# A change to a kernel

A Trainium2 kernel in raw Bass for eight cores. Each change is traced through the code before it is run; then its result is given, and at the end why.

## The inputs

From the reference program:

~~~python
kernel_name = 'mk_recurrent_d1_jaxref_4096_94b1a7'
def setup_inputs(seed: int = 0):
    np.random.seed(seed)
    _w = jnp.asarray
    def _L0_attn_setup():
        import jax, jax.numpy as jnp
        import numpy as np
        N_HEADS = 32
        N_KV_HEADS = 16
        N_EMBD = 4096
        HEAD_DIM = N_EMBD // N_HEADS
        GROUPS = N_HEADS // N_KV_HEADS
        KV_DIM = N_KV_HEADS * HEAD_DIM
        SCALE = 1.0 / np.sqrt(np.float32(N_HEADS))
        key = jax.random.key(seed)
        ks = jax.random.split(key, 4)
        B, T, C = (1, 2048, N_EMBD)
        s = 1.0 / np.sqrt(np.float32(C))
        return {'x': jax.random.normal(ks[0], (B, T, C), dtype=jnp.float32), 'Wq': jax.random.normal(ks[1], (C, C), dtype=jnp.float32) * s, 'bq': jnp.zeros((C,), dtype=jnp.float32), 'Wk': jax.random.normal(ks[2], (KV_DIM, C), dtype=jnp.float32) * s, 'bk': jnp.zeros((KV_DIM,), dtype=jnp.float32), 'Wv': jax.random.normal(ks[3], (KV_DIM, C), dtype=jnp.float32) * s, 'bv': jnp.zeros((KV_DIM,), dtype=jnp.float32)}
    _L0_attn_in = _L0_attn_setup()
    def _L0_ffn_setup():
        import jax, jax.numpy as jnp
        import numpy as np
        R = 16
        ALPHA = 32
        SCALING = ALPHA / R
        E = 8
        TOP_K = 2
        key = jax.random.key(seed)
        ks = jax.random.split(key, 5)
        B, S, D = (4, 2048, 4096)
        x = jax.random.normal(ks[0], (B, S, D), dtype=jnp.float32)
        base_W = jax.random.normal(ks[1], (D, D), dtype=jnp.float32) * 0.02
        router_W = jax.random.normal(ks[2], (E, D), dtype=jnp.float32) * 0.02
        lora_A = jax.random.normal(ks[3], (E, D, R), dtype=jnp.float32) * 0.02
        lora_B = jax.random.normal(ks[4], (E, R, D), dtype=jnp.float32) * 0.02
        return {'x': x, 'base_W': base_W, 'router_W': router_W, 'lora_A': lora_A, 'lora_B': lora_B}
    _L0_ffn_in = _L0_ffn_setup()
    _d = {
        "L0_attn_x": _L0_attn_in["x"],
        "L0_attn_Wq": _L0_attn_in["Wq"],
        "L0_attn_bq": _L0_attn_in["bq"],
        "L0_attn_Wk": _L0_attn_in["Wk"],
        "L0_attn_bk": _L0_attn_in["bk"],
        "L0_attn_Wv": _L0_attn_in["Wv"],
        "L0_attn_bv": _L0_attn_in["bv"],
        "L0_ffn_base_W": _L0_ffn_in["base_W"],
        "L0_ffn_router_W": _L0_ffn_in["router_W"],
        "L0_ffn_lora_A": _L0_ffn_in["lora_A"],
        "L0_ffn_lora_B": _L0_ffn_in["lora_B"],
    }
    _x0 = _d["L0_attn_x"]
    _d["L0_attn_x"] = jax.random.normal(jax.random.fold_in(jax.random.key(seed), 1), (4, 2048, 4096), dtype=_x0.dtype)
    del _x0
    return _d
~~~

## The kernel

This version passes the check below. Parts that the changes do not touch are left out, as marked.

~~~python
import numpy as np
import ml_dtypes
import concourse.bass as bass
import concourse.mybir as mybir
from concourse.bass_utils import run_bass_kernel_spmd
from contextlib import ExitStack
F32 = mybir.dt.float32
BF16 = mybir.dt.bfloat16
AF = mybir.ActivationFunctionType
ALU = mybir.AluOpType
AX = mybir.AxisListType
T = 2048
C = 4096
NCH = 32
NH = 8
# ... lines 16 to 79 stand in the diff
    for ts in range(4):
# ... lines 81 to 101 stand in the diff
    wkqv = nc.dram_tensor("wkqv", [33, 128, 4096], F32, kind="ExternalInput")
    wf = nc.dram_tensor("wf", [NH, 128, 8192], F32, kind="ExternalInput")
    lBi = nc.dram_tensor("lBi", [NH, 128, 256], F32, kind="ExternalInput")
    rti = nc.dram_tensor("rti", [128, 256], F32, kind="ExternalInput")
    bqi = nc.dram_tensor("bqi", [128, 16], F32, kind="ExternalInput")
    bki = nc.dram_tensor("bki", [128, 8], F32, kind="ExternalInput")
    bvi = nc.dram_tensor("bvi", [128, 8], F32, kind="ExternalInput")
    idbi = nc.dram_tensor("idbi", [128, 128], BF16, kind="ExternalInput")
    idfi = nc.dram_tensor("idfi", [8, 8], F32, kind="ExternalInput")
    maski = nc.dram_tensor("maski", [128, 128], BF16, kind="ExternalInput")
# ... lines 112 to 118 stand in the diff
        wr = [en(nc.sbuf_tensor("wr%d" % r, [128, 4096], BF16)) for r in range(2)]
        wfs = en(nc.sbuf_tensor("wfs", [128, 8192], BF16))
# ... lines 121 to 152 stand in the diff
        kp, ex = gt[:, 256:384], gt[:, 384:512]
        m1, m2 = gt[:, 512:528], gt[:, 528:544]
# ... lines 155 to 170 stand in the diff
                  + ["out_st%d" % n for n in range(G)]):
            sem[n] = en(nc.semaphore(n))
        def ring_no(tile):
            kind, i = tile[0], tile[1]
# ... lines 175 to 185 stand in the diff
                    w, n = wfs[:, 4096 * tile[3]:4096 * (tile[3] + 1)], 0
                    insem = sem["wf_in%d" % tile[3]]
                else:
                    n = ring_no(tile) // 2
# ... lines 190 to 197 stand in the diff
                    m = nc.tensor.matmul(dst[:, :], w[:, 128 * ch:128 * ch + 128], xn[:, ts, ch, :],
                                         start=(ch == 0), stop=(ch == NCH - 1))
                if k == 3:
                    m.then_inc(sem["pj_mm"], 1)
            def base_piece(tile, k):
                _, i, m = tile
# ... lines 204 to 227 stand in the diff
                    E.wait_ge(sem["ln_row"], 6 * (ts - 1) + 3)
                E.wait_ge(sem["xin%d" % (4 * ts + e // 2)], 16)
                for c in range(4):
                    nc.tensor.matmul(sums[32 * c:32 * c + 32, :], ones[:, :], xn[:, ts, 4 * e + c, :],
                                     start=(e == 0), stop=(e == 7))
                E.wait_ge(sem["sq_done"], n + 1)
                for c in range(4):
                    m = nc.tensor.matmul(sqs[32 * c:32 * c + 32, :], ones[:, :], sqb[n % 2][:, c, :],
                                         start=(e == 0), stop=(e == 7))
                m.then_inc(sem["sq_used"], 1)
# ... lines 238 to 245 stand in the diff
                for ch in range(NCH):
                    if ts == 0 and ch % 16 == 0:
                        E.wait_ge(sem["la_in%d" % (ch // 16)], 16)
                    w = lA[ch // 16][:, 128 * (ch % 16):128 * (ch % 16) + 128]
                    m = nc.tensor.matmul(S[:, block(ts)], w, xn[:, ts, ch, :], start=(ch == 0), stop=(ch == NCH - 1))
                m.then_inc(sem["mid_mm"], 1)
            E.wait_ge(sem["konst_set"], 3)
            for e in range(8):
                statistics(0, e)
            means(0)
            for ts in range(4):
                for n, tile in enumerate([("K", 0, ts), ("V", 0, ts)]):
                    for k in range(4):
                        proj_piece(tile, k)
                        if ts < 3:
                            statistics(ts + 1, 4 * n + k)
                    if tile == ("K", 0, 3):
                        E.wait_ge(sem["cast_in"], 16)
                        for ch in range(NCH):
                            for t4 in range(4):
                                m = nc.tensor.matmul(Ob[32 * t4:32 * t4 + 8, :], rt[:, 8 * ch:8 * ch + 8], xn[:, t4, ch, :],
                                                     start=(ch == 0), stop=(ch == NCH - 1))
# ... lines 268 to 274 stand in the diff
                for k in range(4):
# ... lines 276 to 345 stand in the diff
                nc.vector.tensor_copy(p32[0], sums).then_inc(sem["p32_v"], 1)
                E.wait_ge(sem["mean_mm"], ts + 1)
                nc.vector.tensor_copy(m32, sums).then_inc(sem["ln_row"], 1)
                E.wait_ge(sem["ln_row"], r0 + 1)
                nc.vector.tensor_mul(v32, m32, m32).then_inc(sem["ln_row"], 1)
                E.wait_ge(sem["ln_row"], r0 + 2)
                nc.vector.tensor_sub(v32, sqs, v32).then_inc(sem["ln_row"], 1)
                E.wait_ge(sem["ln_row"], r0 + 3)
                nc.vector.tensor_scalar(v32, v32, 0.0, None, ALU.max).then_inc(sem["ln_row"], 1)
                E.wait_ge(sem["ln_act"], 2 * ts + 2)
                nc.vector.tensor_copy(rb, r32).then_inc(sem["ln_row"], 1)
                nc.vector.scalar_tensor_tensor(mb, m32, -1.0, r32, ALU.mult, ALU.mult).then_inc(sem["ln_row"], 1)
                E.wait_ge(sem["ln_row"], r0 + 6)
                for q in range(8):
                    xq = xn[:, ts, 4 * q:4 * q + 4, :]
                    n = 16 * ts + 2 * q
                    nc.vector.tensor_mul(xq, xq, rb.unsqueeze(1).to_broadcast([128, 4, 512])).then_inc(sem["xn_op"], 1)
                    E.wait_ge(sem["xn_op"], n + 1)
                    nc.vector.tensor_add(xq, xq, mb.unsqueeze(1).to_broadcast([128, 4, 512])).then_inc(sem["xn_op"], 1)
                    if ts == 0 and q == 0:
# ... lines 366 to 379 stand in the diff
            E.wait_ge(sem["gate_v"], 1)
            nc.vector.tensor_sub(l03, lgn3, m1.unsqueeze(2).to_broadcast([128, 16, 8])).then_inc(sem["gate_v"], 1)
            E.wait_ge(sem["gate_v"], 2)
            nc.vector.tensor_scalar(kp, l0, 0.0, None, ALU.is_ge).then_inc(sem["gate_v"], 1)
            E.wait_ge(sem["gate_v"], 3)
            nc.vector.scalar_tensor_tensor(kp, kp, NEG, l0, ALU.mult, ALU.add).then_inc(sem["gate_v"], 1)
            E.wait_ge(sem["gate_v"], 4)
            nc.vector.tensor_reduce(m2, kp3, AX.X, ALU.max).then_inc(sem["gate_v"], 1)
            E.wait_ge(sem["gate_v"], 5)
            nc.vector.tensor_tensor(kp3, l03, m2.unsqueeze(2).to_broadcast([128, 16, 8]), ALU.is_ge).then_inc(sem["gate_v"], 1)
            E.wait_ge(sem["gate_s"], 2)
            nc.vector.tensor_scalar(iv, te, 0.5, 0.5, ALU.mult, ALU.add).then_inc(sem["gate_v"], 1)
            E.wait_ge(sem["gate_v"], 7)
            nc.vector.reciprocal(iv, iv).then_inc(sem["gate_v"], 1)
            nc.vector.tensor_mul(ex, ex, kp).then_inc(sem["gate_v"], 1)
            E.wait_ge(sem["gate_v"], 9)
            nc.vector.tensor_mul(kp3, ex3, iv.unsqueeze(2).to_broadcast([128, 16, 8])).then_inc(sem["g_done"], 1)
# ... lines 397 to 443 stand in the diff
                kind, i, ts = tile[0:3]
                src = pj[BANK[tile]]
# ... lines 446 to 466 stand in the diff
                E.wait_ge(sem["xin%d" % (n // 2)], 16)
                if n >= 2:
                    E.wait_ge(sem["sq_used"], n - 1)
                nc.scalar.activation(sqb[n % 2], xn[:, ts, 4 * e:4 * e + 4, :], AF.Square).then_inc(sem["sq_done"], 1)
            def partials(ts):
                E.wait_ge(sem["sq_used"], 8 * ts + 8)
                nc.scalar.activation(p32[1], sqs, AF.Identity).then_inc(sem["p32_s"], 1)
            def inverse_root(ts):
                E.wait_ge(sem["ln_row"], 6 * ts + 4)
                nc.scalar.activation(v32, v32, AF.Ln, bias=konst[:, 0:1]).then_inc(sem["ln_act"], 1)
                E.wait_ge(sem["ln_act"], 2 * ts + 1)
                nc.scalar.activation(r32, v32, AF.Exp, scale=-0.5).then_inc(sem["ln_act"], 1)
            for e in range(8):
                squares(0, e)
            E.wait_ge(sem["konst_set"], 3)
            partials(0)
            inverse_root(0)
            for ts in range(4):
# ... lines 485 to 489 left out
                if ts == 0:
                    E.wait_ge(sem["konst_set"], 5)
                evict(("K", 0, ts))
                if ts < 3:
                    for e in range(5, 8):
                        squares(ts + 1, e)
                    partials(ts + 1)
                evict(("V", 0, ts))
                if ts < 3:
                    inverse_root(ts + 1)
                else:
                    E.wait_ge(sem["gate_v"], 5)
                    nc.scalar.activation(ex, l0, AF.Exp).then_inc(sem["gate_s"], 1)
# ... lines 503 to 530 stand in the diff
            def load_ring(n, group):
                E.dma_start(wr[n % 2][:, :], wkqv[group, :, :]).then_inc(sem["wr_in%d" % (n % 2)], 16)
            def load_base(i):
                for h in range(2):
                    E.dma_start(wfs[:, 4096 * h:4096 * h + 4096],
                                wf[i, :, 4096 * h:4096 * h + 4096]).then_inc(sem["wf_in%d" % h], 16)
                E.dma_start(lB[:, :], lBi[i, :, :]).then_inc(sem["lb_in"], 16)
            def load_x(ts):
                for q in range(4):
                    E.dma_start(xn[:, ts, 8 * q:8 * q + 8, :],
                                xb[ts, :, 8 * q:8 * q + 8, :]).then_inc(sem["xin%d" % (4 * ts + q)], 16)
            load_x(0)
            load_ring(0, 0)
            load_ring(1, 8)
            load_x(1)
            for j in range(2):
                E.dma_start(wfs[:, 4096 * j:4096 * j + 4096],
# ... lines 548 to 554 stand in the diff
            load_ring(2, 1)
            E.wait_ge(sem["pj_mm"], ENDS[("V", 0, 3)] + 1)
            load_ring(3, 9)
            E.wait_ge(sem["pj_mm"], ENDS[("Q", 0, 3, 1)] + 1)
            load_base(0)
            for it in ORDER:
# ... lines 561 to 582 stand in the diff
                                accum_op=ALU.add).then_inc(sem["out_st%d" % (f % G)], 16)
            for n in range(G):
                E.wait_ge(sem["out_st%d" % n], 16 * len(range(n, NF, G)))
# ... lines 586 to 594 stand in the diff
                tensor_program(E)
            @block_.vector
            def _(E):
                vector_program(E)
            @block_.scalar
            def _(E):
                scalar_program(E)
            @block_.gpsimd
            def _(E):
                gpsimd_program(E)
            @block_.sync
            def _(E):
                sync_program(E)
    return nc
def _head_cols(h):
    return [np.concatenate([np.arange(q * 128, (q + 1) * 128) for q in (8 * h + i, 16 + 8 * h + i)])
            for i in range(NH)]
def _group(w):
    n = w.shape[0]
    return w.T.reshape(NCH, 128, n).transpose(1, 0, 2).reshape(128, NCH * n)
def _host_prep(inputs):
    x = np.asarray(inputs["L0_attn_x"])
    Wq = np.asarray(inputs["L0_attn_Wq"]); bq = np.asarray(inputs["L0_attn_bq"])
    Wk = np.asarray(inputs["L0_attn_Wk"]); bk = np.asarray(inputs["L0_attn_bk"])
# ... lines 619 to 623 left out
    idb = np.eye(128, dtype=ml_dtypes.bfloat16)
# ... lines 625 to 627 left out
    rt = np.ascontiguousarray(_group(rW)).astype(np.float32)
    lAg = _group(lA.transpose(0, 2, 1).reshape(128, C))
    lBf = lB.reshape(128, C)
    halves = []
    for h in range(2):
        cols = _head_cols(h)
        kv = [np.arange(1024 * h + 128 * i, 1024 * h + 128 * i + 128) for i in range(NH)]
        qr = [c[128 * j:128 * j + 128] for j in range(2) for c in cols]
        groups = [Wk[r] for r in kv] + [Wv[r] for r in kv] + [Wq[r] for r in qr]
        halves.append(dict(
# ... lines 638 to 641 left out
            bki=np.ascontiguousarray(np.stack([bk[r] for r in kv], 1)).astype(np.float32),
            bvi=np.ascontiguousarray(np.stack([bv[r] for r in kv], 1)).astype(np.float32)))
    in_maps = []
    for c in range(8):
# ... lines 646 to 649 left out
        in_maps.append(dict(
            xb=xb, xsel=np.stack([x[b][:, cc] for cc in _head_cols(h)]).astype(np.float32),
            rti=rt, idbi=idb, idfi=idf, maski=mask, **halves[h]))
    return in_maps
def kernel(**inputs):
# ... lines 655 to 657 left out
    outp = np.zeros((4, T, C), dtype=np.float32)
    for c in range(8):
        b = c // 2
        o = np.asarray(res.results[c]["out"], dtype=np.float32)
        for i, cols in enumerate(_head_cols(c % 2)):
            outp[b][:, cols] = o[i]
    return outp
~~~

## The check

Each version is built for the chip and then run in the instruction-level simulator with its race detector on. The run must end, and the outputs must be finite and agree with the reference within bounds. A version can fail by a data race, a semaphore race, a deadlock, NaN or inf, wrong values, a read of memory that it has not written, or a refusal by the build. The simulator fills memory that was never written with NaN and refuses most reads of bytes that still belong to an earlier tile.

## Change 1, to the kernel above

~~~diff
--- before.py
+++ after.py
@@ -16,64 +16,107 @@
 SCALE = 1.0 / float(np.sqrt(np.float32(32)))
 EPS = 1e-5
 NEG = -1e30
-G = 6
+G = 5
+NHALF = NH * 48
 NF = NH * 16
 NSTEP = NH * 32
 def step_of(s):
-    return s // 32, (s % 32) // 2, s % 2
-def rounds_of(s):
-    return 1 if step_of(s)[1] < 8 else 2
+    return s // 32, 15 - (s % 32) // 2, s % 2
+def halves_of(s):
+    i, qb, _ = step_of(s)
+    r = s % 32
+    first = 48 * i + (2 * r if r < 16 else 16 + r)
+    nk = 128 * (qb + 1)
+    return [(first + h, k, min(nk, k + 1024)) for h, k in enumerate(range(0, nk, 1024))]
+def step_of_half(n):
+    r = n % 48
+    return 32 * (n // 48) + (r // 2 if r < 32 else r - 16)
+def max_no(s):
+    return sum(3 if len(halves_of(r)) == 2 else 1 for r in range(s + 1))
+def base_no(i, m):
+    return 16 * i + 15 - m
+def ts_order(i):
+    return (0, 1, 2, 3) if i == 0 else (3, 2, 1, 0)
+def kvq_no(tile):
+    kind, i, ts = tile[0:3]
+    at = ts_order(i).index(ts)
+    if i == 0:
+        return 4 * at + {"K": 0, "V": 1, "Q": 2}[kind] + (tile[3] if kind == "Q" else 0)
+    return 16 * i + {"K": at, "V": 4 + at, "Q": 8 + 2 * at}[kind] + (tile[3] if kind == "Q" else 0)
+def v_no(i, ts):
+    return 4 * i + ts_order(i).index(ts)
 def build_order():
-    items = []
-    for p in range(1, NH + 1):
-        pieces = []
-        if p < NH:
-            kqv = [("K", p, ts) for ts in range(4)] + [("V", p, ts) for ts in range(4)]
-            kqv += [("Q", p, ts, j) for ts in range(4) for j in range(2)]
-            kqv = [(t, k) for t in kqv for k in range(4)]
-            at = [0, 2, 4] + [10 + 5 * m for m in range(13)]
-            fpos = {at[m] + k: (("F", p - 1, m), k) for m in range(16) for k in range(2)}
-            n = 0
-            for pos in range(96):
-                if pos in fpos:
-                    pieces.append(fpos[pos])
-                else:
-                    pieces.append(kqv[n])
-                    n += 1
-            per = 3
-        else:
-            pieces = [(("F", p - 1, m), k) for m in range(16) for k in range(2)]
-            per = 1
-        late = []
-        for pos, (tile, k) in enumerate(pieces):
-            s = (p - 1) * 32 + pos // per
-            if pos % per == 0:
-                if s > 0:
-                    items.append(("T", s - 1, 0))
-                items.append(("S", s))
-            items.append(("P", tile, k))
-            late = [(n - 1, it) for n, it in late]
-            while late and late[0][0] <= 0:
-                items.append(late.pop(0)[1])
-            if tile[0] == "V" and k == 3:
-                late.append((2, ("VT", tile[1], tile[2])))
-            if pos % per == 0 and s > 0 and rounds_of(s - 1) == 2:
-                items.append(("T", s - 1, 1))
-            if pos % per == min(1, per - 1):
-                items.append(("X", s))
-                if s > 0:
-                    items.append(("O", s - 1))
-    items.append(("T", NSTEP - 1, 0))
-    items.append(("T", NSTEP - 1, 1))
-    items.append(("O", NSTEP - 1))
+    kvq = []
+    for p in range(1, NH):
+        tiles = [("K", p, ts) for ts in ts_order(p)] + [("V", p, ts) for ts in ts_order(p)]
+        tiles += [("Q", p, ts, j) for ts in ts_order(p) for j in range(2)]
+        kvq += [(t, k) for t in tiles for k in range(4)]
+    base_at = {}
+    for i in range(NH):
+        for n in range(16):
+            lead = 1 + (3 * n) // 15 if i < NH - 1 else 2
+            base_at.setdefault(max(0, 32 * i + 2 * n - lead), []).append(("F", i, 15 - n))
+    items, soon, late = [], [], []
+    clock, vector_free, scalar_free, open_av = 0.0, 0.0, 0.0, []
+    def put_ready(upto):
+        nonlocal clock
+        soon.sort()
+        while soon and (soon[0][0] <= clock or (soon[0][1][0] == "O" and soon[0][1][1] <= upto)):
+            it = soon.pop(0)[1]
+            items.append(it)
+            if it[0] == "O":
+                clock += 0.06 * (step_of(it[1])[1] + 1)
+    def put_piece(tile, k):
+        nonlocal clock
+        put_ready(-1)
+        items.append(("P", tile, k))
+        clock += 1.75
+        late[:] = [(c - 1, it) for c, it in late]
+        while late and late[0][0] <= 0:
+            items.append(late.pop(0)[1])
+        if tile[0] == "V" and k == 3:
+            late.append((1, ("VT", tile[1], tile[2])))
+    n = 8
+    for tile, k in kvq[:n]:
+        put_piece(tile, k)
+    for i in range(NH):
+        stop = min(64 * i + 42, len(kvq))
+        weight = [1.0 + 1.2 * step_of(s)[1] / 16.0 for s in range(32 * i, 32 * i + 32)]
+        base = sum(2 * len(base_at.get(s, [])) for s in range(32 * i, 32 * i + 32))
+        total, placed = stop - n + base, 0
+        for s in range(32 * i, 32 * i + 32):
+            pieces = [(t, k) for t in base_at.get(s, []) for k in range(2)]
+            target = round(total * sum(weight[:s % 32 + 1]) / sum(weight))
+            i2, qb2, j2 = step_of(min(s + 2, NSTEP - 1))
+            due = kvq.index((("Q", i2, qb2 // 4, j2), 3)) if i2 > 0 else 0
+            while n < stop and (placed + len(pieces) < target or s % 32 == 31 or n <= due):
+                pieces.append(kvq[n])
+                n += 1
+            placed += len(pieces)
+            put_ready(s - 3)
+            keys = 128 * (step_of(s)[1] + 1)
+            both = len(halves_of(s)) == 2
+            for h in range(len(halves_of(s))):
+                items.append(("S", s, h))
+            clock += keys / 2400.0
+            vector_free = max(vector_free, clock) + 0.5 + keys / 960.0 + (0.3 if both else 0.0)
+            scalar_free = max(scalar_free, vector_free)
+            for h, (_, k0, k1) in enumerate(halves_of(s)):
+                soon.append((scalar_free - 0.2, ("X", s, h)))
+                scalar_free += 0.25 + (k1 - k0) / 960.0
+            soon.append((scalar_free + 3.5, ("O", s)))
+            for tile, k in pieces:
+                put_piece(tile, k)
+    clock += 1000.0
+    put_ready(NSTEP)
     return items
 def count_order(items):
-    ends, bank, before, rounds = {}, {}, {}, {}
-    last = [-2, -1]
+    ends, bank, prev = {}, {}, {}
+    last, holder = [-3, -2, 10 ** 6], [None, None, None]
     def begin(tile):
-        b = 0 if last[0] < last[1] else 1
-        bank[tile], before[tile] = b, last[b] + 1
-        last[b] = 10 ** 6
+        b = last.index(min(last))
+        bank[tile], prev[tile] = b, holder[b]
+        last[b], holder[b] = 10 ** 6, tile
     def end(tile):
         ends[tile] = len(ends)
         last[bank[tile]] = ends[tile]
@@ -81,21 +124,14 @@
         for tile in [("K", 0, ts), ("V", 0, ts), ("Q", 0, ts, 0), ("Q", 0, ts, 1)]:
             begin(tile)
             end(tile)
-        if ts == 3:
-            rounds[("RT",)] = len(rounds)
-        rounds[("VT", 0, ts)] = len(rounds)
-        if ts == 3:
-            rounds[("WT", 0)] = len(rounds)
-            rounds[("WT", 1)] = len(rounds)
+    last[2] = -1
     for it in items:
         if it[0] == "P":
             if it[2] == 0:
                 begin(it[1])
             if it[2] == (1 if it[1][0] == "F" else 3):
                 end(it[1])
-        elif it[0] in ("T", "VT"):
-            rounds[it] = len(rounds)
-    return ends, bank, before, rounds
+    return ends, bank, prev
 def build_program():
     nc = bass.Bass("TRN2", target_bir_lowering=False)
     xb = nc.dram_tensor("xb", [4, 128, NCH, 512], F32, kind="ExternalInput")
@@ -112,7 +148,7 @@
     xsel = nc.dram_tensor("xsel", [NH, T, 256], F32, kind="ExternalInput")
     out = nc.dram_tensor("out", [NH, T, 256], F32, kind="ExternalOutput")
     ORDER = build_order()
-    ENDS, BANK, BEFORE, ROUND = count_order(ORDER)
+    ENDS, BANK, PREV = count_order(ORDER)
     with ExitStack() as stack:
         en = stack.enter_context
         xn = en(nc.sbuf_tensor("xn", [128, 4, NCH, 512], BF16))
@@ -121,32 +157,30 @@
         kT = [en(nc.sbuf_tensor("kT%d" % r, [128, T], BF16)) for r in range(2)]
         vt = [en(nc.sbuf_tensor("vt%d" % r, [128, T], BF16)) for r in range(2)]
         qT = [en(nc.sbuf_tensor("qT%d" % j, [128, T], BF16)) for j in range(2)]
-        pp = en(nc.sbuf_tensor("pp", [128, 2 * T], BF16))
+        pp = en(nc.sbuf_tensor("pp", [128, 6 * 1024], BF16))
         midgT = en(nc.sbuf_tensor("midgT", [128, T], BF16))
         gt = en(nc.sbuf_tensor("gt", [128, G * 256], F32))
-        th = en(nc.sbuf_tensor("th", [128, 256], F32))
         vT = en(nc.sbuf_tensor("vT", [128, 512], BF16))
         lB = en(nc.sbuf_tensor("lB", [128, 256], BF16))
-        rt = en(nc.sbuf_tensor("rt", [128, 256], BF16))
         idb = en(nc.sbuf_tensor("idb", [128, 128], BF16))
         ones = en(nc.sbuf_tensor("ones", [128, 32], BF16))
-        mean = en(nc.sbuf_tensor("mean", [128, 128], F32))
         idf = en(nc.sbuf_tensor("idf", [8, 8], F32))
         maskn = en(nc.sbuf_tensor("maskn", [128, 128], BF16))
         bq = en(nc.sbuf_tensor("bq", [128, 16], F32))
         bk = en(nc.sbuf_tensor("bk", [128, 8], F32))
         bv = en(nc.sbuf_tensor("bv", [128, 8], F32))
         konst = en(nc.sbuf_tensor("konst", [128, 1], F32))
-        negm = en(nc.sbuf_tensor("negm", [128, 4], F32))
-        rsum = en(nc.sbuf_tensor("rsum", [128, 4], F32))
-        rcp = en(nc.sbuf_tensor("rcp", [128, 4], F32))
-        pt, ptT = pp[:, 0:T], pp[:, T:2 * T]
+        negm = en(nc.sbuf_tensor("negm", [128, 12], F32))
+        rsum = en(nc.sbuf_tensor("rsum", [128, 12], F32))
+        pt = [pp[:, 1024 * r:1024 * r + 1024] for r in range(3)]
+        ptT = [pp[:, 1024 * r:1024 * r + 1024] for r in range(3, 6)]
         gslot = [gt[:, 256 * n:256 * (n + 1)] for n in range(G)]
         sqb = [pp[:, 0:2048].rearrange("p (c t) -> p c t", t=512),
                pp[:, 2048:4096].rearrange("p (c t) -> p c t", t=512)]
-        p32 = [gt[:, 512:1024], gt[:, 1024:1536]]
+        p32 = [gt[:, 0:512], gt[:, 512:1024]]
+        mean, rt = gt[:, 1024:1152], gt.bitcast(BF16)[:, 2304:2560]
         lA = [kT[1], vt[1]]
-        m32, v32, r32 = gt[:, 0:512], gt[:, 512:1024], gt[:, 1024:1536]
+        m32, v32, r32 = midgT.bitcast(F32)[:, 512:1024], gt[:, 0:512], gt[:, 512:1024]
         rb, mb = midgT[:, 0:512], midgT[:, 512:1024]
         lgT = pp.bitcast(F32)[0:8, 0:2048]
         lgn, l0 = gt[:, 0:128], gt[:, 128:256]
@@ -155,16 +189,16 @@
         te, iv = gt[:, 544:560], gt[:, 560:576]
         wrep, wbig = pp[:, 0:T], pp[:, T:2 * T]
         S = en(nc.psum_tensor("S", [128, 2048], F32))
-        Tb = en(nc.psum_tensor("Tb", [128, 512], F32))
         Ob = en(nc.psum_tensor("Ob", [128, 512], F32))
-        pj = [en(nc.psum_tensor("pj%d" % b, [128, 512], F32)) for b in range(2)]
+        pj = [en(nc.psum_tensor("pj%d" % b, [128, 512], F32)) for b in range(3)]
+        Tb = pj[2]
         Tb16 = Tb.bitcast(BF16)
         sums, sqs = S[:, 1024:1536], S[:, 1536:2048]
         sem = {}
         for n in (["const_in", "cast_in", "konst_set", "sq_done", "sq_used", "p32_v", "p32_s", "mean_mm",
                    "ln_row", "ln_act", "xn_op", "lg_mm", "lg_ev", "gate_v", "gate_s", "mid_mm", "mid_done",
-                   "pj_mm", "pj_free", "s_mm", "max_done", "exp_done", "t_mm", "t_ev", "o_mm", "rcp_done",
-                   "o_ev", "g_done", "lb_in"]
+                   "pj_mm", "kvq_free", "s_mm", "masked", "max_done", "exp_done", "t_mm", "t_ev", "o_mm",
+                   "sum_done", "o_ev", "th_done", "g_done", "lb_in", "v_in", "t_in0", "t_in1", "t_in2"]
                   + ["xin%d" % n for n in range(16)]
                   + ["wr_in0", "wr_in1", "wf_in0", "wf_in1", "la_in0", "la_in1"]
                   + ["preset%d" % n for n in range(NH)]
@@ -175,11 +209,17 @@
             if i == 0:
                 return {"K": 0, "V": 1}[kind]
             return {"K": 4 * i - 2, "V": 4 * i - 1, "Q": 4 * i + (tile[3] if kind == "Q" else 0)}[kind]
-        def last_tile(kind, i, j=0):
-            return (kind, i, 3, j) if kind == "Q" else (kind, i, 3)
+        def av_ready(n):
+            return sem["t_in%d" % (n % 3)], 16 * (n // 3 + 1)
         def block(ts):
             return slice(512 * ts, 512 * ts + 512)
         def tensor_program(E):
+            def wait_bank(tile):
+                old = PREV[tile]
+                if old is not None and old[0] == "F":
+                    E.wait_ge(sem["g_done"], base_no(old[1], old[2]) + 2)
+                elif old is not None:
+                    E.wait_ge(sem["kvq_free"], kvq_no(old) + 1)
             def proj_piece(tile, k):
                 ts, dst = tile[2], pj[BANK[tile]]
                 if tile[0] == "Q" and tile[1] == 0:
@@ -190,8 +230,7 @@
                     w, insem = wr[ring_no(tile) % 2], sem["wr_in%d" % (ring_no(tile) % 2)]
                 if k == 0:
                     E.wait_ge(insem, 16 * (n + 1))
-                    if BEFORE[tile] > 0:
-                        E.wait_ge(sem["pj_free"], BEFORE[tile])
+                    wait_bank(tile)
                 for ch in range(8 * k, 8 * k + 8):
                     if tile == ("K", 0, ts) and ch % 4 == 0:
                         E.wait_ge(sem["xn_op"], 16 * ts + 2 * (ch // 4) + 2)
@@ -204,24 +243,16 @@
                 dst = pj[BANK[tile]][:, 0:256]
                 E.wait_ge(sem["wf_in%d" % k], 16 * (i + 2))
                 if k == 0:
-                    E.wait_ge(sem["pj_free"], BEFORE[tile])
+                    wait_bank(tile)
                 for ch in range(16 * k, 16 * k + 16):
                     nc.tensor.matmul(dst, xn[:, m // 4, ch, 128 * (m % 4):128 * (m % 4) + 128], wfs[:, 256 * ch:256 * ch + 256],
                                      start=(ch == 0), stop=False)
                 if k == 1:
                     E.wait_ge(sem["lb_in"], 16 * (i + 1))
-                    if i == 0 and m == 0:
+                    if i == 0 and m == 15:
                         E.wait_ge(sem["mid_done"], 4)
                     nc.tensor.matmul(dst, midgT[:, 128 * m:128 * m + 128], lB[:, :],
                                      start=False, stop=True).then_inc(sem["pj_mm"], 1)
-            def v_round(i, ts):
-                if i == 0 and ts == 0:
-                    E.wait_ge(sem["const_in"], 16 * 6)
-                E.wait_ge(sem["pj_free"], ENDS[("V", i, ts)] + 1)
-                E.wait_ge(sem["t_ev"], ROUND[("VT", i, ts)])
-                for b in range(4):
-                    m = nc.tensor.transpose(Tb16[:, 128 * b:128 * b + 128], vT[:, 128 * b:128 * b + 128], idb[:, :])
-                m.then_inc(sem["t_mm"], 1)
             def statistics(ts, e):
                 n = 8 * ts + e
                 if ts > 0 and e == 0:
@@ -238,8 +269,8 @@
             def means(ts):
                 E.wait_ge(sem["p32_v"], ts + 1)
                 E.wait_ge(sem["p32_s"], ts + 1)
-                nc.tensor.matmul(sums, mean[:, :], p32[0], start=True, stop=True)
-                nc.tensor.matmul(sqs, mean[:, :], p32[1], start=True, stop=True).then_inc(sem["mean_mm"], 1)
+                nc.tensor.matmul(sums, mean, p32[0], start=True, stop=True)
+                nc.tensor.matmul(sqs, mean, p32[1], start=True, stop=True).then_inc(sem["mean_mm"], 1)
             def low_rank(ts):
                 if ts == 2:
                     E.wait_ge(sem["ln_row"], 6 * 3 + 3)
@@ -268,7 +299,7 @@
                         m.then_inc(sem["lg_mm"], 1)
                 if ts == 3:
                     E.wait_ge(sem["lg_ev"], 4)
-                    E.wait_ge(sem["t_ev"], ROUND[("RT",)])
+                    E.wait_ge(sem["const_in"], 16 * 6)
                     for tc in range(16):
                         m = nc.tensor.transpose(Tb[:, 8 * tc:8 * tc + 8], lgT[:, 128 * tc:128 * tc + 128], idf[:, :])
                     m.then_inc(sem["t_mm"], 1)
@@ -276,70 +307,58 @@
                     proj_piece(("Q", 0, ts, 0), k)
                     if k == 0 and ts < 3:
                         means(ts + 1)
-                v_round(0, ts)
                 for k in range(4):
                     proj_piece(("Q", 0, ts, 1), k)
                 if ts == 3:
                     for r in range(2):
                         E.wait_ge(sem["gate_v"], 10)
-                        E.wait_ge(sem["t_ev"], ROUND[("WT", r)])
+                        E.wait_ge(sem["t_ev"], r + 1)
                         for b in range(8):
                             tc = 8 * r + b
                             m = nc.tensor.transpose(Tb16[:, 128 * b:128 * b + 128], wrep[:, 128 * tc:128 * tc + 128], idb[:, :])
                         m.then_inc(sem["t_mm"], 1)
                 low_rank(ts)
+            E.wait_ge(sem["t_ev"], 3)
             for it in ORDER:
                 if it[0] == "P":
                     if it[1][0] == "F":
                         base_piece(it[1], it[2])
                     else:
                         proj_piece(it[1], it[2])
-                elif it[0] == "VT":
-                    v_round(it[1], it[2])
                 elif it[0] == "S":
-                    s = it[1]
+                    s, h = it[1], it[2]
                     i, qb, j = step_of(s)
-                    nk = 128 * (qb + 1)
-                    E.wait_ge(sem["pj_free"], max(ENDS[("K", i, qb // 4)], ENDS[("Q", i, qb // 4, j)]) + 1)
-                    if s == 0:
+                    n, k0, k1 = halves_of(s)[h]
+                    if h == 0:
+                        E.wait_ge(sem["kvq_free"], max(kvq_no(("K", i, t)) for t in range(qb // 4 + 1)) + 1)
+                        E.wait_ge(sem["kvq_free"], kvq_no(("Q", i, qb // 4, j)) + 1)
+                    if n < 2:
                         E.wait_ge(sem["mid_done"], 4)
                     else:
-                        E.wait_ge(sem["exp_done"], s)
-                    q = qT[j][:, 128 * qb:128 * qb + 128]
-                    for k0 in range(0, nk, 512):
-                        k1 = min(nk, k0 + 512)
-                        nc.tensor.matmul(S[:, k0:k1], q, kT[i % 2][:, k0:k1], start=True, stop=(k1 < nk))
-                    nc.tensor.matmul(S[:, nk - 128:nk], idb[:, :], maskn[:, :],
-                                     start=False, stop=True).then_inc(sem["s_mm"], 1)
-                elif it[0] == "T":
-                    s, r = it[1], it[2]
-                    nb = step_of(s)[1] + 1
-                    if r == 0:
-                        E.wait_ge(sem["exp_done"], s + 1)
-                    E.wait_ge(sem["t_ev"], ROUND[it])
-                    for b in range(8 * r, min(nb, 8 * r + 8)):
-                        m = nc.tensor.transpose(Tb16[:, 128 * (b % 8):128 * (b % 8) + 128],
-                                                pt[:, 128 * b:128 * b + 128], idb[:, :])
-                    m.then_inc(sem["t_mm"], 1)
+                        E.wait_ge(sem["exp_done"], n - 1)
+                    slot = S[:, 1024 * (n % 2):1024 * (n % 2) + 1024]
+                    for k in range(k0, k1, 512):
+                        e = min(k1, k + 512)
+                        m = nc.tensor.matmul(slot[:, k - k0:e - k0], qT[j][:, 128 * qb:128 * qb + 128],
+                                             kT[i % 2][:, k:e], start=True, stop=True)
+                    m.then_inc(sem["s_mm"], 1)
                 elif it[0] == "O":
                     s = it[1]
                     i, qb, j = step_of(s)
-                    E.wait_ge(sem["t_ev"], max(ROUND[("T", s, rounds_of(s) - 1)], ROUND[("VT", i, qb // 4)]) + 1)
-                    if s > 0:
-                        E.wait_ge(sem["o_ev"], s)
-                    for b in range(qb + 1):
-                        m = nc.tensor.matmul(Ob[:, 0:128], ptT[:, 128 * b:128 * b + 128],
-                                             vt[i % 2][:, 128 * b:128 * b + 128], start=(b == 0), stop=(b == qb))
+                    E.wait_ge(sem["v_in"], 16 * max(v_no(i, t) + 1 for t in range(qb // 4 + 1)))
+                    if s >= 4:
+                        E.wait_ge(sem["o_ev"], s - 3)
+                    for n, k0, k1 in halves_of(s):
+                        E.wait_ge(*av_ready(n))
+                        for k in range(k0, k1, 128):
+                            m = nc.tensor.matmul(Ob[:, 128 * (s % 4):128 * (s % 4) + 128],
+                                                 ptT[n % 3][:, k - k0:k - k0 + 128], vt[i % 2][:, k:k + 128],
+                                                 start=(k == 0), stop=(k == 128 * qb))
                     m.then_inc(sem["o_mm"], 1)
         def vector_program(E):
-            def v_evict(i, ts):
-                E.wait_ge(sem["t_mm"], ROUND[("VT", i, ts)] + 1)
-                if i >= 2:
-                    E.wait_ge(sem["o_mm"], 32 * (i - 1))
-                nc.vector.tensor_copy(vt[i % 2][:, block(ts)], Tb16[:, 0:512]).then_inc(sem["t_ev"], 1)
             nc.vector.memset(konst[:, :], EPS).then_inc(sem["konst_set"], 1)
             nc.vector.memset(ones[:, :], 1.0).then_inc(sem["konst_set"], 1)
-            nc.vector.memset(mean[:, :], 1.0 / (32 * C)).then_inc(sem["konst_set"], 1)
+            nc.vector.memset(mean, 1.0 / (32 * C)).then_inc(sem["konst_set"], 1)
             for ts in range(4):
                 r0 = 6 * ts
                 E.wait_ge(sem["sq_used"], 8 * ts + 8)
@@ -366,14 +385,12 @@
                         E.wait_ge(sem["const_in"], 16 * 6)
                         nc.vector.tensor_scalar(bq[:, :], bq[:, :], SCALE, None, ALU.mult).then_inc(sem["konst_set"], 1)
                         nc.vector.tensor_scalar(bv[:, :], bv[:, :], 0.5, None, ALU.mult).then_inc(sem["konst_set"], 1)
-                    if ts > 0 and q == 0:
-                        v_evict(0, ts - 1)
             E.wait_ge(sem["lg_mm"], 1)
             for t4 in range(4):
                 nc.vector.tensor_copy(lgT[:, block(t4)], Ob[32 * t4:32 * t4 + 8, :]).then_inc(sem["lg_ev"], 1)
-            E.wait_ge(sem["t_mm"], ROUND[("RT",)] + 1)
+            E.wait_ge(sem["t_mm"], 1)
             nc.vector.tensor_copy(lgn, Tb[:, 0:128]).then_inc(sem["t_ev"], 1)
-            E.wait_ge(sem["t_ev"], ROUND[("RT",)] + 1)
+            E.wait_ge(sem["t_ev"], 1)
             e8 = "p (c e) -> p c e"
             lgn3, l03, kp3, ex3 = (a.rearrange(e8, e=8) for a in (lgn, l0, kp, ex))
             nc.vector.tensor_reduce(m1, lgn3, AX.X, ALU.max).then_inc(sem["gate_v"], 1)
@@ -397,47 +414,54 @@
             E.wait_ge(sem["g_done"], 1)
             nc.vector.tensor_copy(wrep.rearrange("p (c r) -> p c r", r=16),
                                   kp.unsqueeze(2).to_broadcast([128, 128, 16])).then_inc(sem["gate_v"], 1)
-            v_evict(0, 3)
             for r in range(2):
-                E.wait_ge(sem["t_mm"], ROUND[("WT", r)] + 1)
+                E.wait_ge(sem["t_mm"], r + 2)
                 nc.vector.tensor_copy(wbig[:, 1024 * r:1024 * r + 1024], Tb16[:, :]).then_inc(sem["t_ev"], 1)
-            E.wait_ge(sem["t_ev"], ROUND[("WT", 1)] + 1)
+            E.wait_ge(sem["t_ev"], 3)
             for ts in range(4):
                 E.wait_ge(sem["mid_mm"], ts + 1)
                 nc.vector.tensor_mul(midgT[:, block(ts)], S[:, block(ts)], wbig[:, block(ts)]).then_inc(sem["mid_done"], 1)
             for it in ORDER:
                 if it[0] == "S":
-                    s = it[1]
-                    nk = 128 * (step_of(s)[1] + 1)
-                    E.wait_ge(sem["s_mm"], s + 1)
-                    nc.vector.tensor_reduce(negm[:, s % 4:s % 4 + 1], S[:, 0:nk], AX.X, ALU.max,
+                    s, h = it[1], it[2]
+                    n, k0, k1 = halves_of(s)[h]
+                    both = len(halves_of(s)) == 2
+                    row = S[:, 1024 * (n % 2):1024 * (n % 2) + k1 - k0]
+                    c = 3 * (s % 4)
+                    E.wait_ge(sem["s_mm"], n + 1)
+                    if s >= 4 and h == 0:
+                        E.wait_ge(sem["exp_done"], halves_of(s - 4)[-1][0] + 1)
+                    if h == both:
+                        diag = S[:, 1024 * (n % 2) + k1 - k0 - 128:1024 * (n % 2) + k1 - k0]
+                        nc.vector.tensor_add(diag, diag, maskn[:, :]).then_inc(sem["masked"], 1)
+                        E.wait_ge(sem["masked"], s + 1)
+                    nc.vector.tensor_reduce(negm[:, c + h:c + h + 1], row, AX.X, ALU.max,
                                             negate=True).then_inc(sem["max_done"], 1)
-                elif it[0] == "T":
-                    s, r = it[1], it[2]
-                    c0, c1 = 1024 * r, min(128 * (step_of(s)[1] + 1), 1024 * r + 1024)
-                    E.wait_ge(sem["t_mm"], ROUND[it] + 1)
-                    if r == 0 and s > 0:
-                        E.wait_ge(sem["o_mm"], s)
-                    nc.vector.tensor_copy(ptT[:, c0:c1], Tb16[:, 0:c1 - c0]).then_inc(sem["t_ev"], 1)
-                elif it[0] == "VT":
-                    v_evict(it[1], it[2])
+                    if both and h == 1:
+                        E.wait_ge(sem["max_done"], max_no(s) - 1)
+                        nc.vector.tensor_tensor(negm[:, c + 2:c + 3], negm[:, c:c + 1], negm[:, c + 1:c + 2],
+                                                ALU.min).then_inc(sem["max_done"], 1)
                 elif it[0] == "P" and it[1][0] == "F" and it[2] == 1:
                     _, i, m = it[1]
-                    f = 16 * i + m
-                    E.wait_ge(sem["pj_free"], ENDS[it[1]] + 1)
-                    nc.vector.scalar_tensor_tensor(gslot[f % G], th[:, :], 1.0, gslot[f % G],
+                    f = base_no(i, m)
+                    E.wait_ge(sem["th_done"], f + 1)
+                    nc.vector.scalar_tensor_tensor(gslot[f % G], gslot[f % G], 1.0, pj[BANK[it[1]]][:, 0:256],
                                                    ALU.add, ALU.mult).then_inc(sem["g_done"], 1)
                 elif it[0] == "O":
                     s = it[1]
                     i, qb, j = step_of(s)
-                    f = 16 * i + qb
+                    f = base_no(i, qb)
+                    c = 3 * (s % 4)
+                    E.wait_ge(sem["exp_done"], halves_of(s)[-1][0] + 1)
+                    if len(halves_of(s)) == 2:
+                        nc.vector.tensor_add(rsum[:, c + 2:c + 3], rsum[:, c:c + 1],
+                                             rsum[:, c + 1:c + 2]).then_inc(sem["sum_done"], 1)
+                        E.wait_ge(sem["sum_done"], 16 * i + s % 32 + 1)
+                        c += 2
                     E.wait_ge(sem["o_mm"], s + 1)
-                    E.wait_ge(sem["exp_done"], s + 1)
-                    nc.vector.reciprocal(rcp[:, s % 4:s % 4 + 1], rsum[:, s % 4:s % 4 + 1]).then_inc(sem["rcp_done"], 1)
-                    E.wait_ge(sem["rcp_done"], s + 1)
                     E.wait_ge(sem["g_done"], f + 2)
                     gj = gslot[f % G][:, 128 * j:128 * j + 128]
-                    nc.vector.scalar_tensor_tensor(gj, Ob[:, 0:128], rcp[:, s % 4:s % 4 + 1], gj,
+                    nc.vector.scalar_tensor_tensor(gj, Ob[:, 128 * (s % 4):128 * (s % 4) + 128], rsum[:, c:c + 1], gj,
                                                    ALU.mult, ALU.mult).then_inc(sem["o_ev"], 1)
         def scalar_program(E):
             def evict(tile):
@@ -446,21 +470,22 @@
                 E.wait_ge(sem["pj_mm"], ENDS[tile] + 1)
                 if kind == "K":
                     if i >= 2:
-                        E.wait_ge(sem["s_mm"], 32 * (i - 1))
+                        E.wait_ge(sem["s_mm"], 48 * (i - 1))
                     nc.scalar.activation(kT[i % 2][:, block(ts)], src[:, :], AF.Identity,
-                                         bias=bk[:, i:i + 1]).then_inc(sem["pj_free"], 1)
+                                         bias=bk[:, i:i + 1]).then_inc(sem["kvq_free"], 1)
                 elif kind == "V":
-                    if ts > 0 or i > 0:
-                        E.wait_ge(sem["t_mm"], ROUND[("VT", i, ts - 1) if ts > 0 else ("VT", i - 1, 3)] + 1)
+                    if v_no(i, ts) > 0:
+                        E.wait_ge(sem["v_in"], 16 * v_no(i, ts))
                     nc.scalar.activation(vT[:, :], src[:, :], AF.Identity, bias=bv[:, i:i + 1],
-                                         scale=0.5).then_inc(sem["pj_free"], 1)
+                                         scale=0.5).then_inc(sem["kvq_free"], 1)
                 else:
                     j = tile[3]
                     if i >= 1:
-                        E.wait_ge(sem["s_mm"], 32 * (i - 1) + 8 * ts + 7 + j)
+                        reader = 32 * (i - 1) + 2 * (15 - 4 * ts) + j
+                        E.wait_ge(sem["s_mm"], halves_of(reader)[-1][0] + 1)
                     n = 8 * j + i
                     nc.scalar.activation(qT[j][:, block(ts)], src[:, :], AF.Identity, bias=bq[:, n:n + 1],
-                                         scale=SCALE).then_inc(sem["pj_free"], 1)
+                                         scale=SCALE).then_inc(sem["kvq_free"], 1)
             nc.scalar.preload_act_table_set("natural_log_exp_and_others")
             def squares(ts, e):
                 n = 8 * ts + e
@@ -503,28 +528,33 @@
                     nc.scalar.activation(te, m2, AF.Exp).then_inc(sem["gate_s"], 1)
                 evict(("Q", 0, ts, 0))
                 evict(("Q", 0, ts, 1))
+            E.dma_start(out[0, :, :], xsel[0, :, :]).then_inc(sem["preset0"], 16)
             for it in ORDER:
                 if it[0] == "X":
-                    s = it[1]
-                    nk = 128 * (step_of(s)[1] + 1)
-                    E.wait_ge(sem["max_done"], s + 1)
-                    if s == 0:
-                        E.wait_ge(sem["mid_done"], 4)
-                    else:
-                        E.wait_ge(sem["t_mm"], ROUND[("T", s - 1, rounds_of(s - 1) - 1)] + 1)
-                    nc.scalar.activation(pt[:, 0:nk], S[:, 0:nk], AF.Exp, bias=negm[:, s % 4:s % 4 + 1], scale=1.0,
-                                         accum_out=rsum[:, s % 4:s % 4 + 1]).then_inc(sem["exp_done"], 1)
+                    s, h = it[1], it[2]
+                    n, k0, k1 = halves_of(s)[h]
+                    c = 3 * (s % 4)
+                    if s % 32 == 16 and s // 32 + 1 < NH:
+                        p = s // 32 + 1
+                        E.dma_start(out[p, :, :], xsel[p, :, :]).then_inc(sem["preset%d" % p], 16)
+                    E.wait_ge(sem["max_done"], max_no(s))
+                    if n >= 3:
+                        E.wait_ge(*av_ready(n - 3))
+                    if s >= 4 and h == 0:
+                        E.wait_ge(sem["o_ev"], s - 3)
+                    top = c + 2 if len(halves_of(s)) == 2 else c
+                    nc.scalar.activation(pt[n % 3][:, 0:k1 - k0], S[:, 1024 * (n % 2):1024 * (n % 2) + k1 - k0], AF.Exp,
+                                         bias=negm[:, top:top + 1], scale=1.0,
+                                         accum_out=rsum[:, c + h:c + h + 1]).then_inc(sem["exp_done"], 1)
                 elif it[0] == "P" and it[1][0] == "F":
                     if it[2] == 1:
                         _, i, m = it[1]
-                        f = 16 * i + m
-                        src = pj[BANK[it[1]]][:, 0:256]
+                        f = base_no(i, m)
                         E.wait_ge(sem["pj_mm"], ENDS[it[1]] + 1)
-                        E.wait_ge(sem["g_done"], f + 1)
                         if f >= G:
                             E.wait_ge(sem["out_st%d" % (f % G)], 16 * (f // G))
-                        nc.scalar.activation(th[:, :], src, AF.Tanh, scale=0.5)
-                        nc.scalar.activation(gslot[f % G], src, AF.Identity).then_inc(sem["pj_free"], 1)
+                        nc.scalar.activation(gslot[f % G], pj[BANK[it[1]]][:, 0:256], AF.Tanh,
+                                             scale=0.5).then_inc(sem["th_done"], 1)
                 elif it[0] == "P" and it[2] == 3:
                     evict(it[1])
         def gpsimd_program(E):
@@ -548,7 +578,7 @@
                             wkqv[16 + 8 * j, :, :]).then_inc(sem["wf_in%d" % j], 16)
             for h in range(2):
                 E.dma_start(lA[h][:, :], wkqv[32, :, 2048 * h:2048 * h + 2048]).then_inc(sem["la_in%d" % h], 16)
-            E.dma_start(rt[:, :], rti[:, :]).then_inc(sem["cast_in"], 16)
+            E.dma_start(rt, rti[:, :]).then_inc(sem["cast_in"], 16)
             load_x(2)
             load_x(3)
             E.wait_ge(sem["pj_mm"], ENDS[("K", 0, 3)] + 1)
@@ -561,22 +591,22 @@
                 if it[0] == "P" and it[2] == 3:
                     tile = it[1]
                     i = tile[1]
-                    nxt = {("K", i, 3): ring_no(("Q", i, 0, 0)), ("V", i, 3): ring_no(("Q", i, 0, 1)),
-                           ("Q", i, 3, 0): 4 * i + 2, ("Q", i, 3, 1): 4 * i + 3}.get(tile)
+                    nxt = {("K", i, 0): ring_no(("Q", i, 0, 0)), ("V", i, 0): ring_no(("Q", i, 0, 1)),
+                           ("Q", i, 0, 0): 4 * i + 2, ("Q", i, 0, 1): 4 * i + 3}.get(tile)
                     if nxt is None or nxt > 4 * (NH - 1) + 1:
                         continue
-                    group = {("K", i, 3): 16 + i, ("V", i, 3): 24 + i,
-                             ("Q", i, 3, 0): i + 1, ("Q", i, 3, 1): 9 + i}[tile]
+                    group = {("K", i, 0): 16 + i, ("V", i, 0): 24 + i,
+                             ("Q", i, 0, 0): i + 1, ("Q", i, 0, 1): 9 + i}[tile]
                     E.wait_ge(sem["pj_mm"], ENDS[tile] + 1)
                     load_ring(nxt, group)
-                elif it[0] == "P" and it[1][0] == "F" and it[1][2] == 15 and it[2] == 1 and it[1][1] < NH - 1:
+                elif it[0] == "P" and it[1][0] == "F" and it[1][2] == 0 and it[2] == 1 and it[1][1] < NH - 1:
                     E.wait_ge(sem["pj_mm"], ENDS[it[1]] + 1)
                     load_base(it[1][1] + 1)
                 elif it[0] == "O" and it[1] % 2 == 1:
                     s = it[1]
                     i, qb, _ = step_of(s)
-                    f = 16 * i + qb
-                    if qb == 0:
+                    f = base_no(i, qb)
+                    if qb == 15:
                         E.wait_ge(sem["preset%d" % i], 16)
                     E.wait_ge(sem["o_ev"], s + 1)
                     E.dma_start(out[i, 128 * qb:128 * qb + 128, :], gslot[f % G],
@@ -586,9 +616,24 @@
         def sync_program(E):
             for dst, src in [(idb, idbi), (maskn, maski), (idf, idfi), (bq, bqi), (bk, bki), (bv, bvi)]:
                 E.dma_start(dst[:, :], src[:, :]).then_inc(sem["const_in"], 16)
-            E.wait_ge(sem["wf_in1"], 32)
-            for i in range(NH):
-                E.dma_start(out[i, :, :], xsel[i, :, :]).then_inc(sem["preset%d" % i], 16)
+            def transpose_v(i, ts):
+                E.wait_ge(sem["kvq_free"], kvq_no(("V", i, ts)) + 1)
+                if i >= 2:
+                    E.wait_ge(sem["o_mm"], 32 * (i - 1))
+                E.dma_start_transpose(vt[i % 2][:, block(ts)].rearrange("p (b d) -> p b d", d=128),
+                                      vT[:, :]).then_inc(sem["v_in"], 16)
+            for ts in range(4):
+                transpose_v(0, ts)
+            for it in ORDER:
+                if it[0] == "VT":
+                    transpose_v(it[1], it[2])
+                elif it[0] == "X":
+                    n, k0, k1 = halves_of(it[1])[it[2]]
+                    E.wait_ge(sem["exp_done"], n + 1)
+                    if n >= 3:
+                        E.wait_ge(sem["o_mm"], step_of_half(n - 3) + 1)
+                    E.dma_start_transpose(ptT[n % 3][:, 0:k1 - k0].rearrange("p (b q) -> p b q", q=128),
+                                          pt[n % 3][:, 0:k1 - k0]).then_inc(av_ready(n)[0], 16)
         with nc.Block() as block_:
             @block_.tensor
             def _(E):
~~~

### Trace

1. The diff, hunk by hunk.
- Helpers and `build_order`: G goes from 6 to 5, query blocks run 15 down to 0, rows over 1024 keys split into halves, and a simulated clock places X and O.
- `count_order`: three `pj` banks, `PREV` replaces `BEFORE`, the transpose `ROUND` table goes.
- Buffers: `pp` becomes 6144 wide with three `pt` and three `ptT` slots; `mean` and `rt` move into `gt`; `m32` moves into `midgT`; `th` and `rcp` go; `negm` and `rsum` get 12 columns; `Tb` becomes `pj[2]`.
- Semaphores: `kvq_free`, `masked`, `sum_done`, `th_done`, `v_in`, `t_in0..2` enter; `pj_free` and `rcp_done` go.
- Tensor: PE transposes of V and P removed, S in two 1024-wide slots, O in four 128-wide slots of `Ob`.
- Vector: mask added in PSUM, maxima per half, base product reads PSUM, O eviction changed.
- Scalar: evict waits, exp per half, one Tanh, preset DMAs.
- GpSimd: ring and base reload points, `f` numbering. Sync: DMA transposes of V and P.

2. Aliases. `p32[0]` and `v32` share gt 0:512; `p32[1]` and `r32` share 512:1024. `v32` is first written after `mean_mm`, whose matmuls read both. `mean` is gt 1024:1152. `rt` at bf16 2304:2560 is float columns 1152:1280, the end of a 5*256 tile. Both lie in `gslot[4]`, written by Tanh for f=4. Does that come after their last reads? Tanh waits `pj_mm` of an F tile, and the first F waits `mid_done` 4 on the tensor queue, after `means(3)` and the router matmuls. Closed. `m32` is bf16 columns 1024:2048 of `midgT`, clear of `rb` and `mb` at 0:1024. `wbig` (pp 2048:4096) overlaps `pt[2]` and `ptT[0]`; the first S halves wait `mid_done` 4, so the first exp comes after it.

3. Banks of `pj`. S takes four banks, `Ob` one, `pj` three: eight. During head 0 `last[2]` is 10**6, so bank 2 stays with the transposes. RT raises `t_mm` to 1, WT to 2 and 3; the copies raise `t_ev` to 1, 2, 3, and `E.wait_ge(sem["t_ev"], 3)` stands before ORDER. Later reuse waits `kvq_free` at `kvq_no(old) + 1`, or `g_done` at `base_no + 2`. `g_done` is 1 after the gate and f+2 after base tile f, so the count fits.

4. Evict counters. For i>=1 the projection order is K, V, Q over ts 3,2,1,0, as `kvq_no` numbers it: K(1,3) is 16, Q(1,3,0) is 24. The K evict of head i waits `s_mm` 48*(i-1): 16 double steps and 16 single steps make 48 halves per head. Q's `reader` is the step with qb = 4*ts, the last one that reads that block in descending order. Closed.

5. S and max. For s=0, qb=15: halves (0, 0..1024) and (1, 1024..2048). S half n waits `exp_done` n-1, so half n-2 has left its slot. The diagonal add has one PSUM and one SBUF input and writes 4-byte elements; the reduce waits `masked` s+1. For s=0 two reduces give `max_done` 2, and the min waits `max_no(0)-1 = 2` and gives 3. X waits 3. For s=16, half 32 is single and adds one. Both exps use column c+2, so the halves share one maximum. Closed.

6. Transposes and rings. Exp n waits `t_in` for n-3 before it rewrites `pt[n%3]`; DMA n waits `exp_done` n+1 and `o_mm` of step_of_half(n-3). Half n=2 belongs to s=1, half 47 to s=31. Each `t_in` semaphore has one DMA in flight, because exp n+3 waits on it. `vT` is guarded by `v_in` 16*v_no. All transposes issue from sync, so only one transpose stream exists, as the Trainium skill's DMA page demands.

7. Can PE wait on an exp that the scalar stream places behind an evict of a later piece? S(s,1) needs X(s-1,1). For 2048 keys X1 is due 0.5+2.13+0.3+0.25+1.07-0.2 = 4.05 after the S clock. Two pieces give 3.5, and the next S adds 0.85, so `put_ready` places X before the next piece. In head 7 an odd step can hold one piece, but the following even step begins with an F piece of k=0, which scalar skips; X is placed before k=1. These sampled tight places give no cycle.

8. Ring reloads. With ts descending for i>=1, `("K", i, 0)` is the last user of its weight slot and replaces `("K", i, 3)`; the base reload follows m=0, the last block. Stores use f = 16*i+15-qb and wait `preset` at qb==15. Preset p issues at s%32==16, a single-half step, so once. Tanh waits `out_st` 16*(f//G), which matches G=5.

9. `Ob`. O(s) waits `o_ev` s-3 only, so PE may write slot s%4 while vector reads slot (s-1)%4 in the same 2 KiB bank. The bytes are disjoint, and each O group ends before the next starts, so cleared written-bits lose no partial sum. By the Trainium skill's PSUM page, two engines on one bank and quadrant at once collide on hardware even at disjoint columns. Whether the simulator's detector judges by bank or by bytes is not shown. This is a possible fault, dependent on the schedule.

10. O eviction arithmetic. The old lines computed `nc.vector.reciprocal(rcp..., rsum...)`, waited `rcp_done`, and multiplied `Ob` by `rcp` and then by `gj`. The new lines remove the reciprocal and pass `rsum[:, c:c + 1]` as the scalar. Did the first operation change to a division? The continuation line is unchanged: `ALU.mult, ALU.mult).then_inc(sem["o_ev"], 1)`. Is `rsum` inverted elsewhere? It is written by `accum_out=rsum[:, c + h:c + h + 1]` as the sum of exps, and for double rows by `tensor_add` into c+2. No reciprocal of it remains, and the V bias and 0.5 scale are as before.

11. So each row gets Ob * rsum * g where Ob / rsum * g is needed: off by rsum squared. The sum is at least about 1, because the largest entry gives exp(0). Scores of 128 products scaled by 1/sqrt(32) have a spread near 2, so long rows give sums of order ten and factors of order a hundred. All values stay finite in float32. Only row 0, with one key, is right.

12. The base product is sound: gslot holds tanh(x/2), and (gslot+1)*pj with V halved gives x*sigmoid(x) times attention. It does not compensate for the row sums.

13. Ranking: the missing division is met on every schedule and in nearly every row. The shared `Ob` bank is only a possible conflict on disjoint bytes. Forecast: the run ends and the outputs are finite but disagree with the reference.

Verdict before the run: it gives wrong values (chance of passing: 3 in 100).

### Result

The version failed with a data race.

~~~text
PsumBankConflict: PSUM bank conflict (core 0): PE WRITE(Ob) and the earlier DVE READ(Ob) both use PSUM bank 4, partitions 0-31, and nothing orders them: the earlier instruction is DVE instruction #131 and engine PE is only synchronized with DVE instructions through #128.
Prior Instruction I-14633 : DVE TensorScalarPtr out=[dt.float32@gt_set:[[1280, 128], [1, 128]]] in=[dt.float32@Ob_set:[[512, 128], [1, 128]], dt.float32@rsum_set+2:[[12, 128], [1, 1]], dt.float32@gt_set:[[1280, 128], [1, 128]]] op0=AluOpType.mult reverse0=False op1=AluOpType.mult reverse1=False apply_transpose=False is_tensor_scalar_addr=False is_scalar_tensor_tensor=True is_tensor_tensor_scan=False negate_second_output=False  update:S[o_ev]++1
Current Instruction I-1480 :  PE Matmult out=[dt.float32@Ob_set+128:[[512, 128], [1, 128]]] in=[dt.bfloat16@vt0_set:[[2048, 128], [1, 128]], dt.bfloat16@pp_set+5120:[[6144, 128], [1, 128]]] start_tensor_calc=True stop_tensor_calc=False tile_size=(128, 128) tile_position=(0, 0) 
~~~

## Trying a fix

Step 9 found it: PE instruction I-1480 writes `Ob` columns from 128 while DVE instruction #131, I-14633, reads columns 0 to 127 of bank 4; PE is synchronized only through #128. O(s) must wait for `o_ev` s. The missing division of steps 10 and 11 needs repair too.

~~~diff
--- before.py
+++ after.py
@@ -199,5 +199,5 @@
                    "ln_row", "ln_act", "xn_op", "lg_mm", "lg_ev", "gate_v", "gate_s", "mid_mm", "mid_done",
                    "pj_mm", "kvq_free", "s_mm", "masked", "max_done", "exp_done", "t_mm", "t_ev", "o_mm",
-                   "sum_done", "o_ev", "th_done", "g_done", "lb_in", "v_in", "t_in0", "t_in1", "t_in2"]
+                   "sum_done", "rcp_done", "o_ev", "th_done", "g_done", "lb_in", "v_in", "t_in0", "t_in1", "t_in2"]
                   + ["xin%d" % n for n in range(16)]
                   + ["wr_in0", "wr_in1", "wf_in0", "wf_in1", "la_in0", "la_in1"]
@@ -347,6 +347,6 @@
                     i, qb, j = step_of(s)
                     E.wait_ge(sem["v_in"], 16 * max(v_no(i, t) + 1 for t in range(qb // 4 + 1)))
-                    if s >= 4:
-                        E.wait_ge(sem["o_ev"], s - 3)
+                    if s > 0:
+                        E.wait_ge(sem["o_ev"], s)
                     for n, k0, k1 in halves_of(s):
                         E.wait_ge(*av_ready(n))
@@ -459,4 +459,6 @@
                         E.wait_ge(sem["sum_done"], 16 * i + s % 32 + 1)
                         c += 2
+                    nc.vector.reciprocal(rsum[:, c:c + 1], rsum[:, c:c + 1]).then_inc(sem["rcp_done"], 1)
+                    E.wait_ge(sem["rcp_done"], s + 1)
                     E.wait_ge(sem["o_mm"], s + 1)
                     E.wait_ge(sem["g_done"], f + 2)
~~~

Waiting for `o_ev` s puts every read of `Ob` before the next PE write to its bank. O(s-1) precedes O(s) in ORDER, so a new cycle is unlikely. The in-place reciprocal follows `exp_done` and, for double rows, `sum_done`; `rcp_done` orders its reader, and X(s+4) waits `o_ev` s+1 before rewriting `rsum`. The remaining risk is another bank conflict, a stall in the interleaved order, or a fault in the DMA transposes. Chance of passing: 77 in 100.

The patched version passed the check.

With both repairs in place the check reports no conflict and no wrong value; neither was tried alone, and the patched version was not run on a chip. Waiting for `o_ev` s cures the bank fault. It gives up the overlap of O(s) with the eviction of O(s-1), so the four `Ob` slots stay but no longer serve that purpose. The in-place reciprocal restores the division while keeping `rcp` out.

## Why change 1 failed

The rule for two engines in PSUM goes by bank and 32-partition quadrant, not by address. It is in the message and in the Trainium skill's PSUM page. The four slots of `Ob` are quarters of one 2 KiB bank, so disjoint columns do not separate them. Before the change, `if s > 0: E.wait_ge(sem["o_ev"], s)` ordered each O group after the previous eviction.

A run on the chip would go wrong if the two overlap in time: the page measures `PSUM_COLLISION`, status 1004 and wrong reads, at disjoint columns too. On this kernel that is not run.

The trace in hindsight. Steps 9 and 13 went wrong. Step 9 found the exact hazard and cited the bank rule, then wrote that "Whether the simulator's detector judges by bank or by bytes is not shown" and called the fault "possible". The stated check fails a data race, and the run reports this bank conflict because "nothing orders them", so the missing order is what counts, not the actual timing. For s from 1 to 3, O(s) had no `o_ev` wait at all, and for s >= 4 the wait `s - 3` covered the evictions only through O(s-4). The count `o_mm` runs the other way: it makes the eviction wait for the PE, not the PE for the eviction.

Step 13 ranked the missing reciprocal first. The conflict stopped the run early in head 0, while wrong values appear only in a comparison after the end, so the conflict had to come first.

Steps 10 and 11 hold by the code on the point that `rsum` was never inverted; the patched version inverts it in place. That fault was not run by itself. Step 11's "factors of order a hundred" is an estimate.

To carry over. When a PSUM tile is split into column slots and its reuse wait is relaxed, check whether the slots share a 2 KiB bank: if one engine can access a slot while another accesses its neighbour in the same 32-partition quadrant and nothing orders the two, the check stops the run with a conflict before any value is compared.
